# A change to a kernel

A Trainium2 kernel in raw Bass. Each change is traced through the code before it is run; then its result is given, and at the end why.

## The inputs

From the reference program:

~~~python
kernel_name = 'mk_gps_d1_gnn_r8_78e2d6'
~~~

The reference program's inputs, by name, type and shape:

~~~text
x: float32 [2500, 256]
src: int32 [42500]
dst: int32 [42500]
L0_gnn_W0: float32 [512, 256]
L0_gnn_b0: float32 [256]
L0_gnn_W1: float32 [512, 256]
L0_gnn_b1: float32 [256]
L0_gnn_W2: float32 [512, 256]
L0_gnn_b2: float32 [256]
L0_gnn_Wf: float32 [1024, 256]
L0_gnn_bf: float32 [256]
L0_mix_w_qkv: float32 [256, 768]
L0_mix_b_qkv: float32 [768]
L0_mix_kln_g: float32 [32]
L0_mix_kln_b: float32 [32]
L0_mix_vln_g: float32 [32]
L0_mix_vln_b: float32 [32]
L0_mix_w1: float32 [256, 256]
L0_mix_b1: float32 [256]
L0_mix_w2: float32 [256, 256]
L0_mix_b2: float32 [256]
L0_ffn_Wr: float32 [256, 8]
L0_ffn_br: float32 [8]
L0_ffn_ln_g: float32 [8, 256]
L0_ffn_ln_b: float32 [8, 256]
L0_ffn_W1: float32 [8, 256, 1024]
L0_ffn_b1: float32 [8, 1024]
L0_ffn_W2: float32 [8, 1024, 256]
L0_ffn_b2: float32 [8, 256]
~~~

## The kernel

This version passes the check below. Parts that the changes do not touch are left out, as marked.

~~~python
import contextlib
import numpy as np
import concourse.bass as bass
from concourse import mybir
ALU = mybir.AluOpType
ACT = mybir.ActivationFunctionType
AX_X = mybir.AxisListType.X
F32, F16 = mybir.dt.float32, mybir.dt.float16
I32, U32 = mybir.dt.int32, mybir.dt.uint32
P = 128
N = 2500
D = 256
KD = D // P
NT = (N + P - 1) // P
NP = NT * P
LAST = N - (NT - 1) * P
NC = NP // 512
# ... lines 18 to 35 stand in the diff
H = 1024
KH = H // P
TOPK = 2
# ... lines 39 to 43 left out
AT_B = NT * NP * 2
HALF = KD * NP * 2
def split_memory(mem):
    def view(off, dims, dt):
        size = 4 if dt in (F32, I32, U32) else 2
        n = int(np.prod(dims))
        v = mem[:, off // 2:(off + n * size) // 2]
        if dt != F16:
            v = v.bitcast(dt)
        if len(dims) == 2:
            v = v.rearrange("p (a b) -> p a b", b=dims[1])
        elif len(dims) == 3:
            v = v.rearrange("p (a b c) -> p a b c", b=dims[1], c=dims[2])
        elif len(dims) == 4:
            v = v.rearrange("p (a b c d) -> p a b c d", b=dims[1], c=dims[2], d=dims[3])
        return v
    return view
def build(nc, I, out):
    ctx = contextlib.ExitStack()
    with ctx:
# ... lines 64 to 66 left out
        view = split_memory(mem)
        ps = ctx.enter_context(nc.psum_tensor("ps", [P, 8, 512], F32))
        names = {}
        def S(name):
            if name not in names:
                names[name] = ctx.enter_context(nc.semaphore(name))
            return names[name]
# ... lines 74 to 76 left out
        at = view(0, [NC * NT, 512], F16)
# ... lines 78 to 91 left out
        wf3_hi = view(WR_B + 18432, [KD, D], F16)
        wf3_lo = view(WR_B + 19456, [KD, D], F16)
        w2_hi = view(WR_B + 20480, [KD, D], F16)
        w2_lo = view(WR_B + 21504, [KD, D], F16)
        m1_hi = view(WR_B + 22528, [KD, D], F16)
        m1_lo = view(WR_B + 23552, [KD, D], F16)
# ... lines 98 to 113 stand in the diff
        below = view(C_B + 1024, [P], F32)
        cols = view(C_B + 1536, [P], F32)
# ... lines 116 to 135 stand in the diff
        retb = view(C_B + 2544, [KD], F32)
        nmr = view(C_B + 2560, [NT], F32)
        std = view(C_B + 2640, [NT], F32)
        R_B = C_B + 2720 + 768
# ... lines 140 to 142 left out
        def temp(dims, dt):
            v = view(spot[0], dims, dt)
            spot[0] += -(-int(np.prod(dims)) * (2 if dt == F16 else 4) // 32) * 32
            assert spot[0] <= end[0]
            return v
# ... lines 148 to 153 left out
        wkvc = temp([KD, 512], F32)
        wq = temp([KD, D], F32)
        bkv = temp([512], F32)
        bout = temp([2, D], F32)
        msum = temp([KD, 16], F32)
        bsum = temp([16], F32)
# ... lines 160 to 171 stand in the diff
        wkv_hi = temp([KD, 512], F16)
        spot[0], end[0] = 4 * CHUNK, 5 * CHUNK
        kv_sq = temp([4, 512], F32)
# ... lines 175 to 178 left out
        w1 = temp([KD, D], F32)
        wqT = temp([KD, D + 1], F32)
        bias_kv = temp([512], F32)
        gbkv = temp([4, HC], F32)
        kvm = temp([KD, P], F32)
# ... lines 184 to 191 stand in the diff
                view(EW * e + 8192, [KH, D], F16), view(EW * e + 12288, [KH, D], F16)] for e in range(NE)]
        W1_HI, W1_LO, W2_HI, W2_LO = (i * 2048 for i in range(4))
        EWN = EW // 2
# ... lines 195 to 218 left out
        nblk, cum, cum2, base = small([NE]), small([NE]), small([NE]), small([NE])
# ... lines 220 to 251 left out
        G_BATCH, G_FOLD, G_H1, G_OUT = (8, 4, 4), (8, 4, 4), 4, 4
        OUT_BANK = (2, 3, 5)
        FOLD0 = sum(G_BATCH) * (NT // 4)
# ... lines 255 to 261 stand in the diff
            e.drain().then_inc(S("phase"), 1)
            e.wait_ge(S("phase"), 5 * NBAR_i[e])
        NBAR_i = {}
        def unsorted(e):
            return e.value_load(bad[0:1, 0:1], min_val=0, max_val=1 << 20)
# ... lines 267 to 269 left out
        HALF_LIST = [(wd_hi[:, l], wd_lo[:, l], stg[:, l, 0:2]) for l in range(3)]
# ... lines 271 to 273 left out
        def heads(v, first, n=8):
# ... lines 275 to 278 left out
        def _(sp):
            x = I["x"]
            sp.dma_start(samp_i, I["dsamp"]).then_inc(S("samp_in"), 16)
            sp.dma_start(pair, I["dpair"]).then_inc(S("pair_in"), 16)
            for q, (t0, t1) in enumerate(X_PARTS):
                sp.dma_start(acc[:, t0:t1, :], x[t0 * P:t1 * P, :].rearrange("(t p) d -> p t d", p=P)).then_inc(S(f"x_in{q}"), 16)
            sp.wait_ge(S("pad0"), 1)
            sp.dma_start(acc[0:LAST, NT - 1, :], x[(NT - 1) * P:N, :]).then_inc(S(f"x_in{len(X_PARTS) - 1}"), 16)
            sp.dma_start(wqkv, I["L0_mix_w_qkv"].rearrange("(r p) d -> p r d", p=P)).then_inc(S("wqkv_in"), 16)
            sp.dma_start(w1, I["L0_mix_w1"].rearrange("(r p) d -> p r d", p=P)).then_inc(S("w1_in"), 16)
            for l in range(3):
                sp.dma_start(stg[:, l, 0:4, :], I[f"L0_gnn_W{l}"].rearrange("(r p) d -> p r d", p=P)).then_inc(S("w_in"), 16)
                sp.dma_start(stg[:, l, 4:6, :], I["L0_gnn_Wf"][l * D:(l + 1) * D, :].rearrange("(r p) d -> p r d", p=P)).then_inc(S("w_in"), 16)
            sp.dma_start(stg3, I["L0_gnn_Wf"][3 * D:4 * D, :].rearrange("(r p) d -> p r d", p=P)).then_inc(S("w_in"), 16)
# ... lines 293 to 302 stand in the diff
            sp.dma_start(br, I["L0_ffn_br"].partition_broadcast(P)).then_inc(S("wr_in"), 16)
            for i in range(2 * NE):
                e, w = divmod(i, 2)
                if i < RAW_IN_AT:
                    sp.wait_ge(S("agg"), 2 * NC + -(-(8192 * i + 12288 + 8192) // (AT_B // NC)))
                if i == RAW_IN_AT:
                    sp.wait_ge(S("f3"), NT)
                src = (I["L0_ffn_W1"], I["L0_ffn_W2"])[w][e].rearrange("(k p) n -> p k n", p=P)
                sp.dma_start(ew_raw[i].rearrange("p (k n) -> p k n", k=(KD, KH)[w]), src).then_inc(S(f"ew_in{e}"), 16)
            barrier(sp)
            for q in range(NC):
                sp.wait_ge(S("xn2"), 4 * (q + 1))
                sp.dma_start(xrows[q * 512:(q + 1) * 512, :].rearrange("(t p) d -> p t d", p=P), xn2[:, 4 * q:4 * q + 4, :]).then_inc(S("xrows"), 16)
            sp.wait_ge(S("ew_lo"), 2 * NE)
            sp.dma_start(b2_all, I["L0_ffn_b2"].rearrange("e d -> (e d)").partition_broadcast(P)).then_inc(S("b2_in"), 16)
            barrier(sp)
            barrier(sp)
            for c in range(NC):
                for q, y_ in enumerate((y1, y2)):
                    rows = min(512, N - c * 512)
                    full = rows // P
                    r0 = q * NP + c * 512
                    sp.dma_start(y_[:, 4 * c:4 * c + full, :], yrows[r0:r0 + full * P, :].rearrange("(t p) d -> p t d", p=P)).then_inc(S(f"y_in{c}"), 16)
                    if rows % P:
                        sp.dma_start(y_[0:LAST, NT - 1, :], yrows[r0 + full * P:r0 + rows, :]).then_inc(S(f"y_in{c}"), 16)
            for c in range(NC):
                sp.wait_ge(S("final"), 4 * (c + 1))
                if c < NC - 1:
                    sp.dma_start(out[c * 512:(c + 1) * 512, :].rearrange("(t p) d -> p t d", p=P), acc[:, 4 * c:4 * c + 4, :]).then_inc(S("out"), 16)
            sp.dma_start(out[4 * (NC - 1) * P:(NT - 1) * P, :].rearrange("(t p) d -> p t d", p=P), acc[:, 4 * (NC - 1):NT - 1, :]).then_inc(S("out"), 16)
            sp.dma_start(out[(NT - 1) * P:N, :], acc[0:LAST, NT - 1, :]).then_inc(S("out"), 16)
            sp.wait_ge(S("out"), 16 * (NC + 1))
        @block.gpsimd
        def _(pool):
            pool.memset(ident, 0.0)
            pool.memset(below, 1.0)
            pool.memset(ones, 1.0)
            pool.memset(ones16, 1.0)
            pool.memset(onesq, 1.0)
            pool.memset(kv_n[:, :, D + P:D + P + 1], 1.0)
            pool.memset(kv_n[:, :, D + 2 * P + 1:D + 2 * P + 2], 1.0)
# ... lines 344 to 354 stand in the diff
            bd = blockdiag.rearrange("p (a c) -> p a c", c=HC)
            pool.affine_select(out=bd, in_=bd, compare_op=ALU.is_ge, fill=0.0, base=0,
                               pattern=[[-HC, 4], [0, HC]], channel_multiplier=1).then_inc(S("fill"), 1)
            pool.wait_ge(S("fill"), 2)
            pool.affine_select(out=bd, in_=bd, compare_op=ALU.is_ge, fill=0.0, base=HC - 1,
                               pattern=[[HC, 4], [0, HC]], channel_multiplier=-1)
# ... lines 361 to 370 stand in the diff
            pool.wait_ge(S("xn"), 1)
            pool.tensor_tensor(acc, acc, xn, ALU.add).then_inc(S("acc"), 1)
            pool.wait_ge(S("bias_in"), 16 * BIAS_DMAS)
            pool.tensor_tensor(bout[:, 0], bout[:, 0], bout[:, 1], ALU.add).then_inc(S("acc"), 1)
            pool.wait_ge(S("acc"), 2)
            pool.tensor_tensor(acc, acc, bout[:, 0:1, :].to_broadcast([P, NT, D]), ALU.add).then_inc(S("acc"), 1)
            for b in range(NT // 4):
                pool.wait_ge(S("kn"), b + 1)
                for t in range(4):
                    k3 = kv_n[:, t, 0:256].rearrange("p (h c) -> p h c", c=HC)
                    ins = pool.tensor_tensor(k3, k3, gbkv[:, 0:1, :].to_broadcast([P, HEADS, HC]), ALU.mult)
                ins.then_inc(S("kg"), 1)
                pool.wait_ge(S("kg"), b + 1)
                for t in range(4):
                    k3 = kv_n[:, t, 0:256].rearrange("p (h c) -> p h c", c=HC)
# ... lines 386 to 391 stand in the diff
                    for f in range(2):
                        n = 512 if c < NC - 1 else LASTC
                        pool.wait_ge(S("own"), 2 * NC * l + 2 * c + f + 1)
                        pool.tensor_tensor(tmp_p[:, f, 0:n], tmp_p[:, f, 0:n], has[:, c * 512:c * 512 + n], ALU.mult).then_inc(S("own_has"), 1)
            barrier(pool)
# ... lines 397 to 401 left out
            pool.iota(valid, [[0, 1]], base=0, channel_multiplier=1, allow_small_or_imprecise_dtypes=True).then_inc(S("blk"), 1)
            def gather(b):
                pool.wait_ge(S("e_turned"), b + 1)
                pool.indirect_dma_start(out=x_in[:, b % 2], out_offset=None, in_=xrows,
                                        in_offset=bass.IndirectOffsetOnAxis(ap=x_row[:, b:b + 1], axis=0)).then_inc(S(f"e_x{b % 2}"), 16)
            def scatter(b):
                pool.wait_ge(S("e_out"), b + 3)
                pool.indirect_dma_start(out=yrows, out_offset=bass.IndirectOffsetOnAxis(ap=y_row[:, b:b + 1], axis=0),
                                        in_=y_out[:, b % 2], in_offset=None).then_inc(S(f"e_y{b % 2}"), 16)
# ... lines 411 to 415 left out
            barrier(pool)
# ... lines 417 to 431 left out
            barrier(pool)
        @block.vector
        def _(v):
            steps = [0]
            def step(ins):
                steps[0] += 1
                ins.then_inc(S("v_step"), 1)
# ... lines 439 to 458 stand in the diff
                last = q == len(X_PARTS) - 1
                v.wait_ge(S(f"x_in{q}"), 32 if last else 16)
                for t in range(t0, t1 + last):
# ... lines 462 to 471 left out
            for i, (hi, lo, raw) in enumerate(HALF_LIST[:-1]):
                v.wait_ge(S("w_hi"), i + 1)
                ins = v.scalar_tensor_tensor(lo, raw, WS, hi, ALU.mult, ALU.subtract)
            ins.then_inc(S("w_lo"), 1)
            for i in range(2 * NC):
                k, c = divmod(i, NC)
                v.wait_ge(S("xt_hi"), i + 1)
                v.tensor_tensor(ht_lo[:, k, c * 512:(c + 1) * 512], ps[:, X_BANK[i % 4], :],
# ... lines 480 to 495 stand in the diff
                v.tensor_reduce(msum[:, k].rearrange("p (s h) -> p h s", s=2),
                                wqkv[:, k].rearrange("p (h s c) -> p h s c", s=3, c=HC)[:, :, 1:3, :], AX_X, ALU.add)
            step(v.tensor_reduce(bsum, bkv.rearrange("p (s c) -> p s c", c=HC), AX_X, ALU.add))
            v.tensor_scalar(msum, msum, 1.0 / HC, None, ALU.mult)
            step(v.tensor_scalar(bsum, bsum, 1.0 / HC, None, ALU.mult))
# ... lines 501 to 506 left out
            v.tensor_tensor(bias_kv.rearrange("p (s c) -> p s c", c=HC), bkv.rearrange("p (s c) -> p s c", c=HC),
                            bsum.rearrange("p (s o) -> p s o", o=1).to_broadcast([P, 16, HC]), ALU.subtract).then_inc(S("wkvc"), 1)
            hi, lo, raw = HALF_LIST[-1]
            v.wait_ge(S("w_hi"), NSPLIT)
            v.scalar_tensor_tensor(lo, raw, WS, hi, ALU.mult, ALU.subtract).then_inc(S("w_lo"), 1)
            v.wait_ge(S("colsT"), 1)
            step(v.tensor_copy(cols, ps[:, 0, 0:P]))
            v.wait_ge(S("wqT"), 1)
            for G in range(KD):
                v.tensor_copy(wqT[:, G, 0:D], ps[:, 1, G * D:(G + 1) * D])
# ... lines 517 to 539 stand in the diff
                if b:
                    v.wait_ge(S("kn"), b)
                for t in range(4):
                    ins = v.scalar_tensor_tensor(kv_z[:, t], ps[:, t, :], 1.0 / WS, bias_kv, ALU.mult, ALU.add)
# ... lines 544 to 546 left out
                v.tensor_reduce(kst, kv_sq.rearrange("p t (s c) -> p (t s) c", c=HC), AX_X, ALU.add).then_inc(S("kv_var"), 1)
# ... lines 548 to 568 left out
            v.tensor_tensor(kvm, kvt, blockdiag.rearrange("p (o c) -> p o c", o=1).to_broadcast([P, KD, P]), ALU.mult).then_inc(S("kvm"), 1)
# ... lines 570 to 581 left out
            v.tensor_tensor(b1p, ps[:, 1, 0:KD], cols[:, 102:104], ALU.add).then_inc(S("m1_lo"), 1)
            for i in range(2 * NC):
# ... lines 584 to 587 left out
                v.tensor_tensor(h1_lo[:, f, c * 512:(c + 1) * 512], h1f[:, f], h1_hi[:, f, c * 512:(c + 1) * 512], ALU.subtract).then_inc(S("h1_lo"), 1)
            v.wait_ge(S("acc"), 3)
            for t in range(NT):
                if t % 2 == 0:
# ... lines 592 to 631 stand in the diff
            v.sem_inc(S("h_lo"), 4)
            v.sem_inc(S("pre"), 2)
            barrier(v)
            def low_weights(i):
                e, w = divmod(i, 2)
# ... lines 637 to 639 left out
                v.scalar_tensor_tensor(w_e[e][2 * w + 1].rearrange("p k n -> p (k n)"), ew_raw[i], WS,
                                       w_e[e][2 * w].rearrange("p k n -> p (k n)"), ALU.mult, ALU.subtract).then_inc(S("ew_lo"), 1)
# ... lines 642 to 644 left out
            for l in range(3):
                with v.Fori(0, NC) as c:
                    for u in range(4):
# ... lines 648 to 650 left out
                        v.scalar_tensor_tensor(acc[:, bass.ds(t, 1), :], ps[:, BANK[u]:BANK[u] + 1, D:2 * D], 1.0 / WS, acc[:, bass.ds(t, 1), :], ALU.mult, ALU.add).then_inc(S("g_lo"), 1)
# ... lines 652 to 655 left out
                def new_h(c, n):
                    v.wait_ge(S("agg"), NC * l + c + 1)
                    for f in range(2):
                        i = 2 * NC * l + 2 * c + f
                        v.wait_ge(S("h_lo"), i + 3)
                        v.tensor_tensor(tmp_t[:, f:f + 1, 0:n], ps[:, bass.ds(2 * (c % 2) + f, 1), 0:n],
                                        rcnt.rearrange("p (o n) -> p o n", o=1)[:, :, bass.ds(c * 512, n)], ALU.mult).then_inc(S("mean"), 1)
# ... lines 663 to 667 left out
                    for f in range(2):
                        i = 2 * NC * l + 2 * c + f
                        v.wait_ge(S("h_hi"), i + 1)
                        v.scalar_tensor_tensor(ht_lo[:, f, bass.ds(c * 512, n)], tmp_t[:, f, 0:n], 0.0,
                                               ht_hi[:, f, bass.ds(c * 512, n)], ALU.max, ALU.subtract).then_inc(S("h_lo"), 1)
# ... lines 673 to 681 left out
            for t in range(NT + 2):
                if t < NT:
                    v.wait_ge(S("f3"), t + 1)
                    v.scalar_tensor_tensor(acc[:, t], ps[:, BANK[t % 4], 0:D], 1.0 / WS, acc[:, t], ALU.mult, ALU.add).then_inc(S("f3_acc"), 1)
# ... lines 686 to 692 left out
            barrier(v)
            v.wait_ge(S("std"), 2)
            step(v.reciprocal(rstd, std))
            v.scalar_tensor_tensor(nmr, mv[:, :, 0], -1.0, rstd, ALU.mult, ALU.mult).then_inc(S("nmr"), 1)
# ... lines 697 to 737 left out
            src, dst = tot_a, tot_b
            s_ = 1
            while s_ < NT:
                v.tensor_tensor(dst[:, s_:NT], src[:, s_:NT], src[:, 0:NT - s_], ALU.add)
                step(v.tensor_copy(dst[:, 0:s_], src[:, 0:s_]))
                src, dst = dst, src
# ... lines 744 to 859 left out
            barrier(v)
            for t in range(NT):
# ... lines 862 to 865 left out
                v.scalar_tensor_tensor(acc[0:n, t], y2[0:n, t], wgt[0:n, 1, t:t + 1], acc[0:n, t], ALU.mult, ALU.add).then_inc(S("final"), 1)
        @block.scalar
        def _(a):
            a.wait_ge(S("consts"), 1)
            rows = [(I["L0_ffn_b1"].rearrange("e (j p) -> (e j) p", p=P), 0, NE * KH),
# ... lines 871 to 879 left out
            for s_ in range(2):
                a.dma_start(bkv[:, s_ * 256:(s_ + 1) * 256].rearrange("p (h c) -> p h c", c=HC), bq[1 + s_:2 + s_, :, :].to_broadcast([P, HEADS, HC])).then_inc(S("bias_in"), 16)
            for i, n in enumerate(("kln_g", "kln_b", "vln_g", "vln_b")):
                a.dma_start(gbkv[:, i], I[f"L0_mix_{n}"].partition_broadcast(P)).then_inc(S("bias_in"), 16)
            a.dma_start(bout[:, 0], I["L0_gnn_bf"].partition_broadcast(P)).then_inc(S("bias_in"), 16)
            a.dma_start(bout[:, 1], I["L0_mix_b2"].partition_broadcast(P)).then_inc(S("bias_in"), 16)
# ... lines 886 to 888 left out
            for i, (hi, lo, raw) in enumerate(HALF_LIST[:-1]):
                if i < 3:
                    a.wait_ge(S("wd"), i + 1)
                a.activation(hi, raw, ACT.Copy, scale=WS).then_inc(S("w_hi"), 1)
            for i in range(2 * NC):
                k, c = divmod(i, NC)
                a.wait_ge(S("xt"), i + 1)
# ... lines 896 to 908 stand in the diff
                if b:
                    a.wait_ge(S("kv_var"), b)
                a.activation(kv_sq, kv_z, ACT.Square).then_inc(S("kv_sq"), 1)
                if b == 0:
                    a.wait_ge(S("keycols"), 1)
# ... lines 914 to 924 left out
            a.activation(m1_hi, ps[:, 0, :].rearrange("p (k d) -> p k d", k=KD), ACT.Copy, scale=WS).then_inc(S("m1_hi"), 1)
# ... lines 926 to 928 left out
            for i in range(2 * NC):
# ... lines 930 to 935 left out
                a.activation(h1_hi[:, f, c * 512:(c + 1) * 512], h1f[:, f], ACT.Copy).then_inc(S("h1_hi"), 1)
                if f == 1:
                    counts(H10 + G_H1 * c, G_H1)
# ... lines 939 to 954 stand in the diff
                a.wait_ge(S(f"ew_in{e}"), 32)
                if i >= 2:
                    a.wait_ge(S("ew_lo"), i - 1)
                a.activation(w_e[e][2 * w].rearrange("p k n -> p (k n)"), ew_raw[i], ACT.Copy, scale=WS).then_inc(S("ew_hi"), 1)
            for l in range(3):
                with a.Fori(0, NC) as c:
                    for u in range(4):
                        t = 4 * c + u
                        a.wait_ge(S("g"), NT * l + t + 1)
                        a.activation(g_hi[:, bass.ds(t, 1), :], ps[:, BANK[u]:BANK[u] + 1, 0:D], ACT.Copy, scale=1.0 / WS).then_inc(S("g_hi"), 1)
                def new_h(c, n):
                    for f in range(2):
# ... lines 967 to 969 left out
                        a.activation(tmp_p[:, f:f + 1, 0:n], ps[:, bass.ds(4 + 2 * (c % 2) + f, 1), 0:n], ACT.Identity,
                                     bias=cols[:, 96 + 2 * l + f:97 + 2 * l + f], scale=1.0 / WS).then_inc(S("own"), 1)
                    for f in range(2):
                        i = 2 * NC * l + 2 * c + f
                        a.wait_ge(S("pre"), i + 3)
                        a.activation(ht_hi[:, f, bass.ds(c * 512, n)], tmp_t[:, f, 0:n], ACT.Relu).then_inc(S("h_hi"), 1)
# ... lines 976 to 984 left out
            barrier(a)
# ... lines 986 to 990 left out
            for h in range(NT // 2):
# ... lines 992 to 999 left out
                a.activation(yT[:, h % 2], ps[:, h % 2, :].rearrange("p (k n) -> p k n", n=P), ACT.Copy).then_inc(S("yT_in"), 1)
# ... lines 1001 to 1007 left out
            a.sem_inc(S("e_gelu"), 2)
            barrier(a)
            a.preload_act_table(ACT.Gelu)
            def gelu(b, u):
# ... lines 1012 to 1020 left out
                a.activation(h_hi[:, u], hf[:, u], ACT.Copy).then_inc(S("e_hi"), 1)
# ... lines 1022 to 1027 left out
            a.nop()
            barrier(a)
        @block.tensor
        def _(pe):
            def three(out_, w_hi, w_lo, x_hi, x_lo, first, last):
# ... lines 1033 to 1051 stand in the diff
                if i >= 4:
                    pe.wait_ge(S("xt_lo"), i - 3)
                for q in range(4):
                    ins = pe.transpose(ps[:, X_BANK[i % 4], q * P:(q + 1) * P], xn[:, 4 * c + q, k * P:(k + 1) * P], ident)
# ... lines 1056 to 1058 left out
            pe.wait_ge(S("widx"), 1)
            pe.transpose(ps[:, 0, 0:P], stack, ident).then_inc(S("colsT"), 1)
            pe.wait_ge(S("wkvc"), 1)
            pe.wait_ge(S("bad"), 1)
            for G in range(KD):
                for k in range(KD):
# ... lines 1065 to 1086 stand in the diff
            pe.wait_ge(S("xt_lo"), 2 * NC)
            pe.wait_ge(S("w_lo"), 2)
            def keys_values(b):
# ... lines 1090 to 1097 left out
            for b in range(NT // 4 + 1):
                if b < NT // 4:
                    g0 = sum(G_BATCH) * b
# ... lines 1101 to 1103 left out
                if b:
                    pe.wait_ge(S("k_ready"), b)
                    pe.wait_ge(S("keycols"), 1)
                    for t in range(4):
                        n = P if 4 * (b - 1) + t < NT - 1 else LAST
                        first, last = b == 1 and t == 0, b == NT // 4 and t == 3
# ... lines 1110 to 1144 left out
            for t in range(NT):
                if t >= 3:
                    pe.wait_ge(S("mix_acc"), t - 2)
                for k in range(KD):
                    n = slice(t * P, (t + 1) * P)
                    ins = three(ps[:, OUT_BANK[t % 3], 0:D], h1_hi[:, k, n], h1_lo[:, k, n], w2_hi[:, k], w2_lo[:, k], k == 0, k == KD - 1)
                ins.then_inc(S("mix_out"), 1)
                if t % 2:
                    sums(OUT0 + G_OUT * (t // 2), G_OUT)
# ... lines 1154 to 1181 stand in the diff
            barrier(pe)
            for l in range(3):
                with pe.Fori(0, NC) as c:
# ... lines 1185 to 1229 left out
            barrier(pe)
# ... lines 1231 to 1309 left out
def lay_out(inputs):
    arrays = {k: np.ascontiguousarray(v) for k, v in inputs.items() if k not in ("src", "dst")}
    src, dst = np.asarray(inputs["src"]), np.asarray(inputs["dst"])
# ... lines 1313 to 1330 left out
~~~

## The check

Each version is built for the chip and then run in the instruction-level simulator with its race detector on. The run must end, and the outputs must be finite and agree with the reference within bounds. A version can fail by a data race, a semaphore race, a deadlock, NaN or inf, wrong values, a read of memory that it has not written, or a refusal by the build. The simulator fills memory that was never written with NaN and refuses most reads of bytes that still belong to an earlier tile.

## Change 1, to the kernel above

~~~diff
--- before.py
+++ after.py
@@ -18,18 +18,21 @@
 LASTC = N - (NC - 1) * 512
 E_ALL = 42500
 NOWHERE = 4095
-GW = 16
+GW = 4
 NG = NP // GW
-GB = NG // 2
 STEP = 16
-WIN = 3 * P
+WIN = P
 NWIN = 2688
 NS = NWIN // P
 EC = (E_ALL + P - 1) // P
 KEYS = NT * GW
-PASSES = (E_ALL + WIN - 1) // WIN
-GC = 512 // GW
+UNIT = 4
+NU = NG // UNIT
+UC = 512 // (UNIT * GW)
 SETS = 4
+BG = SETS * UNIT
+EA = STEP * NWIN // P
+EA_ROWS = EA // STEP
 HEADS = 8
 HC = D // HEADS
 NE = 8
@@ -98,16 +101,12 @@
         RC_B = WR_B + 24576
         rcnt = view(RC_B, [NP], F32)
         has = view(RC_B + 10240, [NP], F16)
-        src_hot = view(RC_B, [SETS // 2, P, 6], F16)
-        key_hot = view(RC_B + SETS * 768, [SETS, 3, KEYS], F16)
-        iota_key = view(RC_B + SETS * 2688, [KEYS], F16)
-        iota_p = view(RC_B + SETS * 2688 + 640, [P, 6], F16)
-        key_now = view(RC_B + SETS * 2688 + 640 + 1536, [3, SETS], F32)
-        lo_now = view(RC_B + SETS * 2688 + 640 + 1536 + SETS * 12, [SETS // 2, 6], F16)
-        assert SETS * 2688 + 640 + 1536 + SETS * 18 <= 15360
+        src_hot = [view(RC_B + 4096 * i, [BG // 2, P, 2], F16) for i in range(2)]
+        key_hot = [view(RC_B + 8192 + 2560 * i, [BG // 2, KEYS, 2], F16) for i in range(2)]
+        iota_p = view(RC_B + 13312, [P, 2], F16)
+        iota_key = view(RC_B + 13824, [KEYS, 2], F16)
         C_B = RC_B + 15360
-        cols_t = view(C_B + 2720 + 768, [6, NG], F32)
-        key_t, lo_t = cols_t[:, 0:3], cols_t[:, 3:6]
+        key_t, lo_t = (view(C_B + 2720 + 768 + 2 * NG * i, [NG], F16) for i in range(2))
         R_B0 = C_B + 2720
         ident = view(C_B, [P], F32)
         ones = view(C_B + 512, [P], F32)
@@ -116,20 +115,15 @@
         ones16 = view(C_B + 2048, [2], F16)
         mv = view(C_B + 2112, [NT, 2], F32)
         rstd = view(C_B + 2304, [NT], F32)
-        grp = view(C_B + 2400, [2], F32)
-        cnts = view(C_B + 2416, [4], F32)
-        excess = view(C_B + 2432, [2], F32)
         viol = view(C_B + 2440, [1], F32)
-        widx = view(C_B + 2448, [2], U32)
         bad = view(C_B + 2456, [1], I32)
         eps = view(C_B + 2464, [1], F32)
         iota8 = view(C_B + 2496, [NE], F32)
         onesq = view(R_B0, [P], F16)
-        any_s, any_d = view(AT_B + 2 * HALF, [WIN], I32), view(AT_B + 2 * HALF + 1536, [WIN], I32)
-        any_k, any_lo = view(AT_B + 2 * HALF + 3072, [WIN], F32), view(AT_B + 2 * HALF + 4608, [WIN], F32)
-        any_a, any_b, any_c = (view(AT_B + 2 * HALF + 6144 + 3072 * i, [2, WIN], F32) for i in range(3))
-        any_i = view(AT_B + 2 * HALF + 15360, [WIN], I32)
-        ident16 = view(AT_B + 2 * HALF + 17408, [P], F16)
+        ANY_B = AT_B + 2 * HALF
+        any_s, any_d = view(ANY_B, [EA], I32), view(ANY_B + 1344, [EA], I32)
+        any_sf, any_df, any_now = (view(ANY_B + 2688 + 1344 * i, [EA], F32) for i in range(3))
+        iota_any, any_src, any_dst = (view(ANY_B + 6720 + 1024 * i, [512], F16) for i in range(3))
         blockdiag = view(R_B0 + 256, [P], F32)
         onecol = view(C_B + 2528, [1], F32)
         b1p = view(C_B + 2536, [KD], F32)
@@ -160,12 +154,19 @@
         stack = temp([P], F32)
         samp_i = temp([NS], I32)
         samp = temp([NS], F32)
-        lt = temp([NS, NG + 2], F16)
-        bounds = temp([NG + 2], F16)
+        samp_p, samp_c = temp([NS], I32), temp([NS], I32)
+        part, chunk = temp([NS], F32), temp([NS], F32)
+        lt = temp([NS, P + 2], F16)
+        bounds = temp([P + 2], F16)
+        chunk_is, chunk_lt = temp([NS, NC], F16), temp([NS, NC], F32)
+        iota_c, before, before16 = temp([NC], F32), temp([NC], F32), temp([NC], F16)
+        gbase = temp([NC], F32)
+        cnts, excess, over = temp([2, NC], F32), temp([NC], F32), temp([1], F32)
+        widx = temp([NC], U32)
         pair = temp([EC + 1], I32)
         cmp = temp([EC], F32)
-        win_s = temp([2, WIN], I32)
-        win_d = temp([2, WIN], I32)
+        win_s = temp([NC, WIN], I32)
+        win_d = temp([NC, WIN], I32)
         spot[0], end[0] = 3 * CHUNK, 4 * CHUNK
         kv_z = temp([4, 512], F32)
         kv_n = temp([4, 514], F32)
@@ -184,8 +185,8 @@
         sk = temp([KD], F32)
         kst = temp([4, 16], F32)
         kst2 = temp([4, 16], F32)
-        ka, kb, kc, klo = (view(i * 3072, [2, WIN], F32) for i in range(4))
-        ki = view(4 * 3072, [2, WIN], I32)
+        ki = view(0, [NC, WIN], I32)
+        ka, kc, klo = (view(2560 * (i + 1), [NC, WIN], F32) for i in range(3))
         st6 = view(R_B, [NT, 6], F32)
         EW = 16384
         w_e = [[view(EW * e, [KD, H], F16), view(EW * e + 4096, [KD, H], F16),
@@ -255,7 +256,7 @@
         H10 = FOLD0 + sum(G_FOLD)
         OUT0 = H10 + G_H1 * NC
         LAST0 = OUT0 + G_OUT * (NT // 2)
-        assert H10 == 3 * GC and OUT0 % SETS == 0 and LAST0 < NG
+        assert H10 == 3 * UC and OUT0 % SETS == 0 and LAST0 < NU
         BANK = (2, 3, 0, 1)
         def barrier(e):
             NBAR_i[e] = NBAR_i.get(e, 0) + 1
@@ -293,10 +294,11 @@
             sp.dma_start(stgw2, I["L0_mix_w2"].rearrange("(r p) d -> p r d", p=P)).then_inc(S("w_in"), 16)
             barrier(sp)
             with sp.If(unsorted(sp) > 0):
-                with sp.Fori(0, PASSES) as q:
-                    sp.wait_ge(S("any_read"), q + 1)
-                    for tab, dst in ((I["srcw"], any_s), (I["dstw"], any_d)):
-                        sp.dma_start(dst[0:GB], tab[bass.ds(q * (WIN // STEP), 1), :].to_broadcast([GB, WIN])).then_inc(S("any_in"), 16)
+                for tab, dst in ((I["srcw"], any_s), (I["dstw"], any_d)):
+                    rows = tab.rearrange("(p r) w -> p r w", r=EA_ROWS)
+                    for o in range(0, EA, WIN):
+                        n = min(WIN, EA - o)
+                        sp.dma_start(dst[:, o:o + n], rows[:, o // STEP, 0:n]).then_inc(S("any_in"), 16)
             sp.nop()
             barrier(sp)
             sp.dma_start(wr, I["L0_ffn_Wr"].rearrange("(k p) e -> p k e", p=P)).then_inc(S("wr_in"), 16)
@@ -344,11 +346,12 @@
             pool.memset(blockdiag, 1.0 / N)
             pool.memset(stack, 0.0)
             pool.memset(eps, EPS).then_inc(S("fill"), 1)
-            pool.iota(bounds, [[GW, NG + 2]], base=0, channel_multiplier=0, allow_small_or_imprecise_dtypes=True)
-            pool.iota(iota_key, [[1, KEYS]], base=1, channel_multiplier=0, allow_small_or_imprecise_dtypes=True)
-            pool.iota(iota_p, [[1, P], [0, 6]], base=0, channel_multiplier=0, allow_small_or_imprecise_dtypes=True)
+            pool.iota(bounds, [[1, P + 2]], base=0, channel_multiplier=0, allow_small_or_imprecise_dtypes=True)
+            pool.iota(iota_c, [[1, NC]], base=0, channel_multiplier=0, allow_small_or_imprecise_dtypes=True)
+            pool.iota(gbase, [[512, NC]], base=0, channel_multiplier=GW, allow_small_or_imprecise_dtypes=True)
+            pool.iota(iota_key, [[1, NT], [32, GW], [0, 2]], base=0, channel_multiplier=0, allow_small_or_imprecise_dtypes=True)
+            pool.iota(iota_p, [[1, P], [0, 2]], base=0, channel_multiplier=0, allow_small_or_imprecise_dtypes=True)
             pool.iota(iota8, [[1, NE]], base=0, channel_multiplier=0, allow_small_or_imprecise_dtypes=True)
-            pool.iota(grp, [[-GW * GB, 2]], base=0, channel_multiplier=-GW, allow_small_or_imprecise_dtypes=True)
             pool.wait_ge(S("fill"), 1)
             pool.affine_select(out=ident, in_=ident, compare_op=ALU.not_equal, fill=1.0, base=0,
                                pattern=[[-1, P]], channel_multiplier=1)
@@ -361,10 +364,10 @@
             pool.affine_select(out=below, in_=below, compare_op=ALU.is_gt, fill=0.0, base=0,
                                pattern=[[1, P]], channel_multiplier=-1).then_inc(S("consts"), 1)
             pool.wait_ge(S("widx"), 1)
-            for b in range(2):
+            for b in range(NC):
                 for tab, dst in ((I["srcw"], win_s), (I["dstw"], win_d)):
-                    pool.indirect_dma_start(out=dst[0:GB, b, :], out_offset=None, in_=tab,
-                                            in_offset=bass.IndirectOffsetOnAxis(ap=widx[0:GB, b:b + 1], axis=0)).then_inc(S("win_in"), 16)
+                    pool.indirect_dma_start(out=dst[:, b, :], out_offset=None, in_=tab,
+                                            in_offset=bass.IndirectOffsetOnAxis(ap=widx[:, b:b + 1], axis=0)).then_inc(S("win_in"), 16)
             pool.wait_ge(S("w_in"), 128)
             for l in range(3):
                 pool.tensor_tensor(stg[:, l, 0:2], stg[:, l, 0:2], stg[:, l, 2:4], ALU.subtract).then_inc(S("wd"), 1)
@@ -386,6 +389,7 @@
                     ins = pool.tensor_tensor(k3, k3, gbkv[:, 1:2, :].to_broadcast([P, HEADS, HC]), ALU.add)
                 ins.then_inc(S("k_ready"), 1)
             barrier(pool)
+            pool.iota(iota_any, [[1, 512]], base=0, channel_multiplier=0, allow_small_or_imprecise_dtypes=True).then_inc(S("any_iota"), 1)
             barrier(pool)
             with pool.Fori(0, 3) as l:
                 for c in range(NC):
@@ -439,20 +443,32 @@
                 v.wait_ge(S("v_step"), steps[0])
             v.memset(acc[:, NT - 1, :], 0.0).then_inc(S("pad0"), 1)
             v.wait_ge(S("samp_in"), 16)
-            step(v.tensor_copy(samp, samp_i))
+            v.tensor_scalar(samp_p, samp_i, 2, P - 1, ALU.logical_shift_right, ALU.bitwise_and)
+            step(v.tensor_scalar(samp_c, samp_i, 9, None, ALU.logical_shift_right))
+            v.tensor_copy(part, samp_p)
+            step(v.tensor_copy(chunk, samp_c))
             v.wait_ge(S("consts"), 1)
-            for c in range(NS):
-                ins = v.tensor_scalar(lt[:, c, :], bounds, samp[:, c:c + 1], None, ALU.is_gt)
-            ins.then_inc(S("lt"), 1)
+            def across(row, n):
+                return row.rearrange("p (o n) -> p o n", o=1).to_broadcast([P, NS, n])
+            def each(col, n):
+                return col.rearrange("p (s o) -> p s o", o=1).to_broadcast([P, NS, n])
+            step(v.tensor_tensor(chunk_lt, across(iota_c, NC), each(chunk, NC), ALU.is_gt))
+            v.tensor_tensor(chunk_is, across(iota_c, NC), each(chunk, NC), ALU.is_equal)
+            step(v.tensor_reduce(before, chunk_lt.rearrange("p s c -> p c s"), AX_X, ALU.add))
+            v.tensor_copy(before16, before)
+            v.tensor_tensor(lt, across(bounds, P + 2), each(part, P + 2), ALU.is_gt).then_inc(S("lt"), 1)
+            v.tensor_scalar(iota_key, iota_key, 1.0 / 32, None, ALU.mult)
             v.wait_ge(S("pair_in"), 16)
             step(v.tensor_tensor(cmp, pair[:, 0:EC], pair[:, 1:EC + 1], ALU.is_gt))
             step(v.tensor_reduce(viol, cmp, AX_X, ALU.add))
             v.wait_ge(S("counted"), 1)
-            step(v.tensor_copy(cnts[0:GB, :], ps[0:GB, 0, 0:4]))
-            step(v.tensor_scalar(cnts[0:GB, 0:2], cnts[0:GB, 0:2], -1.0, 0.0, ALU.add, ALU.max))
-            v.tensor_copy(widx[0:GB, :], cnts[0:GB, 0:2]).then_inc(S("widx"), 1)
-            step(v.tensor_tensor(excess[0:GB, :], cnts[0:GB, 2:4], cnts[0:GB, 0:2], ALU.subtract))
-            v.tensor_scalar(excess[0:GB, :], excess[0:GB, :], float(WIN // STEP), None, ALU.is_gt).then_inc(S("excess"), 1)
+            step(v.tensor_copy(cnts, ps[:, 0, 0:2 * NC].rearrange("p (q c) -> p q c", q=2)))
+            step(v.tensor_scalar(cnts[:, 0], cnts[:, 0], -1.0, 0.0, ALU.add, ALU.max))
+            v.tensor_copy(widx, cnts[:, 0]).then_inc(S("widx"), 1)
+            step(v.tensor_tensor(excess, cnts[:, 1], cnts[:, 0], ALU.subtract))
+            step(v.tensor_scalar(excess, excess, float(WIN // STEP), None, ALU.is_gt))
+            step(v.tensor_reduce(over, excess, AX_X, ALU.add))
+            v.tensor_tensor(viol, viol, over, ALU.add).then_inc(S("excess"), 1)
             v.wait_ge(S("badsum"), 1)
             v.tensor_copy(bad[0:1, :], ps[0:1, 1, 0:1]).then_inc(S("bad"), 1)
             for q, (t0, t1) in enumerate(X_PARTS):
@@ -480,16 +496,10 @@
                                 ht_hi[:, k, c * 512:(c + 1) * 512], ALU.subtract).then_inc(S("xt_lo"), 1)
             v.wait_ge(S("w_lo"), 1)
             v.wait_ge(S("win_in"), 64)
-            g = slice(0, GB)
-            v.tensor_scalar(ki[g], win_s[g], 7, 4, ALU.logical_shift_right, ALU.logical_shift_left)
-            for b in range(2):
-                v.tensor_scalar(ka[g, b], win_d[g, b], grp[g, b:b + 1], None, ALU.add)
-            step(v.tensor_scalar(win_s[g], win_s[g], 127, None, ALU.bitwise_and))
-            v.tensor_scalar(kb[g], ka[g], 0.0, None, ALU.is_ge)
-            v.tensor_copy(klo[g], win_s[g])
-            step(v.tensor_tensor(kc[g], ki[g], ka[g], ALU.add))
-            step(v.scalar_tensor_tensor(ka[g], ka[g], float(GW), kb[g], ALU.is_lt, ALU.mult))
-            v.scalar_tensor_tensor(kc[g], kc[g], 1.0, ka[g], ALU.add, ALU.mult).then_inc(S("keys"), 1)
+            v.tensor_scalar(ki, win_s, 31 * P, None, ALU.bitwise_and)
+            step(v.tensor_tensor(ka, win_d, gbase.rearrange("p (c o) -> p c o", o=1).to_broadcast([P, NC, WIN]), ALU.subtract))
+            v.scalar_tensor_tensor(kc, ka, 32.0 * P, ki, ALU.mult, ALU.add)
+            v.tensor_tensor(klo, win_s, ki, ALU.subtract).then_inc(S("keys"), 1)
             v.wait_ge(S("wqkv_in"), 16)
             v.wait_ge(S("bias_in"), 16 * BIAS_DMAS)
             for k in range(KD):
@@ -517,23 +527,20 @@
                 ins = v.tensor_copy(wqT[:, G, D:D + 1], cols[:, 104 + G:105 + G])
             ins.then_inc(S("wqT_in"), 1)
             v.wait_ge(S("keysT"), 1)
-            v.tensor_copy(key_t, ps[:, 4, 0:3 * NG].rearrange("p (j g) -> p j g", j=3))
-            v.tensor_copy(lo_t, ps[:, 5, 0:3 * NG].rearrange("p (j g) -> p j g", j=3)).then_inc(S("keycols"), 1)
+            v.tensor_scalar(key_t[:, 0:512], ps[:, 4, :], 1.0 / (32 * P), None, ALU.mult)
+            v.tensor_scalar(key_t[:, 512:NG], ps[:, 6, 0:P], 1.0 / (32 * P), None, ALU.mult)
+            v.tensor_copy(lo_t[:, 0:512], ps[:, 5, :])
+            v.tensor_copy(lo_t[:, 512:NG], ps[:, 6, P:2 * P]).then_inc(S("keycols"), 1)
             v.wait_ge(S("keycols"), 1)
-            def hots(g0, n):
-                with v.Fori(0, n // SETS) as k:
-                    v.wait_ge(S("hot"), SETS * k + g0 + 1)
-                    cols = bass.ds(SETS * k + g0, SETS)
-                    v.tensor_copy(key_now, key_t[:, :, cols])
-                    v.tensor_copy(lo_now.rearrange("p a (u j) -> p j (a u)", j=3), lo_t[:, :, cols]).then_inc(S("cols_now"), 1)
-                    v.wait_ge(S("cols_now"), k + (g0 // SETS + 1))
-                    for u in range(SETS):
-                        if u % 2 == 0:
-                            v.wait_ge(S("grp_sum"), SETS * k + (g0 + u + 2))
-                            v.tensor_tensor(src_hot[:, u // 2], iota_p, lo_now[:, u // 2:u // 2 + 1, :].to_broadcast([P, P, 6]), ALU.is_equal)
-                        for j in range(3):
-                            ins = v.tensor_scalar(key_hot[:, u, j, :], iota_key, key_now[:, j, u:u + 1], None, ALU.is_equal)
-                        ins.then_inc(S("hot"), 1)
+            def hots(u0, n):
+                for b in range(u0 // SETS, (u0 + n) // SETS):
+                    if b >= 2:
+                        v.wait_ge(S("grp_sum"), SETS * (b - 1))
+                    lo_b, key_b = (t[:, BG * b:BG * (b + 1)].rearrange("p (k o j) -> p k o j", o=1, j=2) for t in (lo_t, key_t))
+                    v.tensor_tensor(src_hot[b % 2], iota_p.rearrange("p (o n) j -> p o n j", o=1).to_broadcast([P, BG // 2, P, 2]),
+                                    lo_b.to_broadcast([P, BG // 2, P, 2]), ALU.is_equal)
+                    v.tensor_tensor(key_hot[b % 2], iota_key.rearrange("p (o n) j -> p o n j", o=1).to_broadcast([P, BG // 2, KEYS, 2]),
+                                    key_b.to_broadcast([P, BG // 2, KEYS, 2]), ALU.is_equal).then_inc(S("hot"), 1)
             for b in range(NT // 4):
                 g0 = sum(G_BATCH) * b
                 v.wait_ge(S("kv"), b + 1)
@@ -592,40 +599,28 @@
                     hots(OUT0 + G_OUT * (t // 2), G_OUT)
                 v.wait_ge(S("mix_out"), t + 1)
                 v.scalar_tensor_tensor(acc[:, t], ps[:, OUT_BANK[t % 3], 0:D], 1.0 / WS, acc[:, t], ALU.mult, ALU.add).then_inc(S("mix_acc"), 1)
-            hots(LAST0, NG - LAST0)
+            hots(LAST0, NU - LAST0)
             barrier(v)
             with v.If(unsorted(v) > 0):
-                v.memset(at, 0.0)
-                v.tensor_copy(ident16, ident).then_inc(S("any_zero"), 1)
-                v.sem_inc(S("any_read"), 1)
+                v.wait_ge(S("any_iota"), 1)
+                v.wait_ge(S("any_in"), 6 * 16)
+                v.tensor_copy(any_sf, any_s)
+                v.tensor_copy(any_df, any_d).then_inc(S("any_step"), 1)
+                v.sem_inc(S("any_sum"), 1)
                 v.sem_inc(S("any_out"), 1)
-                with v.Fori(0, PASSES) as q:
-                    v.wait_ge(S("any_in"), 32 * (q + 1))
-                    v.wait_ge(S("any_out"), NG * q + 1)
-                    v.tensor_scalar(any_i[g], any_s[g], 7, 4, ALU.logical_shift_right, ALU.logical_shift_left)
-                    for b in range(2):
-                        v.tensor_scalar(any_a[g, b], any_d[g], grp[g, b:b + 1], None, ALU.add)
-                    v.tensor_scalar(any_s[g], any_s[g], 127, None, ALU.bitwise_and).then_inc(S("any_step"), 1)
-                    v.wait_ge(S("any_step"), 4 * q + 1)
-                    v.tensor_copy(any_k[g], any_i[g])
-                    v.tensor_copy(any_lo[g], any_s[g]).then_inc(S("any_read"), 1)
-                    v.tensor_scalar(any_b[g], any_a[g], 0.0, None, ALU.is_ge).then_inc(S("any_step"), 1)
-                    v.wait_ge(S("any_step"), 4 * q + 2)
-                    v.tensor_tensor(any_c[g], any_a[g], any_k[g].rearrange("p (o w) -> p o w", o=1).to_broadcast([GB, 2, WIN]), ALU.add).then_inc(S("any_step"), 1)
-                    v.wait_ge(S("any_step"), 4 * q + 3)
-                    v.scalar_tensor_tensor(any_a[g], any_a[g], float(GW), any_b[g], ALU.is_lt, ALU.mult).then_inc(S("any_step"), 1)
-                    v.wait_ge(S("any_step"), 4 * q + 4)
-                    v.scalar_tensor_tensor(any_c[g], any_c[g], 1.0, any_a[g], ALU.add, ALU.mult).then_inc(S("any_keys"), 1)
-                    v.wait_ge(S("any_keysT"), q + 1)
-                    v.tensor_copy(key_t, ps[:, 4, 0:3 * NG].rearrange("p (j g) -> p j g", j=3))
-                    v.tensor_copy(lo_t, ps[:, 5, 0:3 * NG].rearrange("p (j g) -> p j g", j=3)).then_inc(S("any_cols"), 1)
-                    with v.Fori(0, NG) as gi:
-                        v.wait_ge(S("any_cols"), q + 1)
-                        v.wait_ge(S("any_out"), NG * q + gi + 1)
-                        for j in range(3):
-                            v.tensor_scalar(src_hot[:, 0, :, j], iota_p[:, :, 0], lo_t[:, j, bass.ds(gi, 1)], None, ALU.is_equal)
-                            ins = v.tensor_scalar(key_hot[:, 0, j, :], iota_key, key_t[:, j, bass.ds(gi, 1)], None, ALU.is_equal)
-                        ins.then_inc(S("any_hot"), 1)
+                v.wait_ge(S("any_step"), 1)
+                with v.Fori(0, NC) as c:
+                    v.tensor_copy(any_now, any_sf).then_inc(S("any_step"), 1)
+                    with v.Fori(0, NC) as k:
+                        with v.Fori(0, EA) as e:
+                            v.wait_ge(S("any_step"), (NC + 1) * c + k + 2)
+                            v.wait_ge(S("any_sum"), (NC * EA) * c + EA * k + e + 1)
+                            v.tensor_scalar(any_src, iota_any, any_now[:, bass.ds(e, 1)], None, ALU.is_equal)
+                            v.tensor_scalar(any_dst, iota_any, any_df[:, bass.ds(e, 1)], None, ALU.is_equal).then_inc(S("any_hot"), 1)
+                        v.wait_ge(S("any_sum"), (NC * EA) * c + EA * k + EA + 1)
+                        v.tensor_copy(at[:, bass.ds(NT * c + 4 * k, 4), :], ps[:, 0:4, :]).then_inc(S("any_out"), 1)
+                        v.tensor_scalar(any_now, any_now, -512.0, None, ALU.add).then_inc(S("any_step"), 1)
+                    v.tensor_scalar(any_df, any_df, -512.0, None, ALU.add)
             v.nop()
             v.sem_inc(S("g_lo"), 4)
             v.sem_inc(S("f3_acc"), 4)
@@ -896,13 +891,12 @@
                 a.activation(ht_hi[:, k, c * 512:(c + 1) * 512], ps[:, X_BANK[i % 4], :], ACT.Copy).then_inc(S("xt_hi"), 1)
             a.wait_ge(S("wkvc"), 1)
             a.activation(HALF_LIST[-1][0], HALF_LIST[-1][2], ACT.Copy, scale=WS).then_inc(S("w_hi"), 1)
-            def counts(g0, n):
-                c = g0 // GC
-                with a.Fori(0, n // SETS) as k:
-                    for u in range(SETS):
-                        a.wait_ge(S("grp_sum"), SETS * k + (g0 + u + 1 + SETS))
-                        a.activation(at[:, c * NT:(c + 1) * NT, bass.ds(GW * SETS * k + GW * (g0 + u - c * GC), GW)],
-                                     ps[:, 6 + u % 2, 0:KEYS].rearrange("p (s d) -> p s d", d=GW), ACT.Copy).then_inc(S("grp_free"), 1)
+            def counts(u0, n):
+                for u in range(u0, u0 + n):
+                    c, o = u // UC, UNIT * GW * (u % UC)
+                    a.wait_ge(S("grp_sum"), u + 1)
+                    a.activation(at[:, c * NT:(c + 1) * NT, o:o + UNIT * GW].rearrange("p s (g d) -> p s g d", d=GW),
+                                 ps[:, 6 + u % 2, 0:UNIT * KEYS].rearrange("p (g s d) -> p s g d", g=UNIT, d=GW), ACT.Copy).then_inc(S("grp_free"), 1)
             for b in range(NT // 4):
                 g0 = sum(G_BATCH) * b
                 a.wait_ge(S("kv_z"), b + 1)
@@ -939,16 +933,7 @@
             a.wait_ge(S("h1_lo"), 2 * NC)
             for i in range(NT // 2):
                 counts(OUT0 + G_OUT * i, G_OUT)
-            counts(LAST0, NG - LAST0)
-            barrier(a)
-            with a.If(unsorted(a) > 0):
-                with a.Fori(0, PASSES) as q:
-                    for c in range(NC):
-                        with a.Fori(0, GC) as gi:
-                            a.wait_ge(S("any_sum"), NG * q + GC * c + gi + 1)
-                            a.activation(at[:, c * NT:(c + 1) * NT, bass.ds(GW * gi, GW)], ps[:, 0, 0:KEYS].rearrange("p (s d) -> p s d", d=GW),
-                                         ACT.Copy).then_inc(S("any_out"), 1)
-            a.nop()
+            counts(LAST0, NU - LAST0)
             barrier(a)
             def high_weights(i):
                 e, w = divmod(i, 2)
@@ -1033,19 +1018,15 @@
                 pe.matmul(out_, w_hi, x_hi, start=first, stop=False)
                 pe.matmul(out_, w_hi, x_lo, start=False, stop=False)
                 return pe.matmul(out_, w_lo, x_hi, start=False, stop=last)
-            pe.sem_inc(S("grp_sum"), SETS)
-            pe.sem_inc(S("grp_free"), 2)
-            pe.sem_inc(S("hot"), 1)
             pe.wait_ge(S("consts"), 1)
             pe.wait_ge(S("lt"), 1)
-            for q, lo in enumerate((0, GB, 1, GB + 1)):
+            for q in range(2):
                 for c in range(NS):
-                    ins = pe.matmul(ps[0:GB, 0, q:q + 1], lt[:, c, lo:lo + GB], ones16[:, 0:1], start=c == 0, stop=c == NS - 1)
+                    pe.matmul(ps[:, 0, NC * q:NC * (q + 1)], lt[:, c, q:q + P], chunk_is[:, c, :], start=c == 0, stop=False)
+                ins = pe.matmul(ps[:, 0, NC * q:NC * (q + 1)], onesq, before16, start=False, stop=True)
             ins.then_inc(S("counted"), 1)
             pe.wait_ge(S("excess"), 1)
-            pe.matmul(ps[0:1, 1, 0:1], ones[0:GB, 0:1], excess[0:GB, 0:1], start=True, stop=False)
-            pe.matmul(ps[0:1, 1, 0:1], ones[0:GB, 0:1], excess[0:GB, 1:2], start=False, stop=False)
-            pe.matmul(ps[0:1, 1, 0:1], ones[:, 0:1], viol, start=False, stop=True).then_inc(S("badsum"), 1)
+            pe.matmul(ps[0:1, 1, 0:1], ones[:, 0:1], viol, start=True, stop=True).then_inc(S("badsum"), 1)
             pe.wait_ge(S("xn"), 1)
             for i in range(2 * NC):
                 k, c = divmod(i, NC)
@@ -1065,22 +1046,25 @@
                     ins = pe.transpose(ps[:, 1, G * D + k * P:G * D + (k + 1) * P], wq[:, k, G * P:(G + 1) * P], ident)
             ins.then_inc(S("wqT"), 1)
             pe.wait_ge(S("keys"), 1)
-            for b in range(2):
-                for j in range(3):
-                    o = j * NG + b * GB
-                    pe.transpose(ps[:, 4, o:o + GB], kc[0:GB, b, j * P:(j + 1) * P], ident[0:GB, 0:GB])
-                    ins = pe.transpose(ps[:, 5, o:o + GB], klo[0:GB, b, j * P:(j + 1) * P], ident[0:GB, 0:GB])
+            pe.wait_ge(S("xt_lo"), 2 * NC)
+            for c in range(NC):
+                key_o, lo_o = ((4, c * P), (5, c * P)) if c < 4 else ((6, 0), (6, P))
+                pe.transpose(ps[:, key_o[0], key_o[1]:key_o[1] + P], kc[:, c], ident)
+                ins = pe.transpose(ps[:, lo_o[0], lo_o[1]:lo_o[1] + P], klo[:, c], ident)
             ins.then_inc(S("keysT"), 1)
-            def sums(g0, n):
-                with pe.Fori(0, n // SETS) as k:
-                    for u in range(SETS):
-                        pe.wait_ge(S("hot"), SETS * k + (g0 + u + 2))
-                        pe.wait_ge(S("grp_free"), SETS * k + (g0 + u + 1))
-                        for j in range(3):
-                            ins = pe.matmul(ps[:, 6 + u % 2, 0:KEYS], src_hot[:, u // 2, :, 3 * (u % 2) + j], key_hot[:, u, j, :], start=j == 0, stop=j == 2)
-                        ins.then_inc(S("grp_sum"), 1)
+            def sums(u0, n):
+                for u in range(u0, u0 + n):
+                    b, q = divmod(u, SETS)
+                    if q == 0:
+                        pe.wait_ge(S("hot"), b + 1)
+                    if u >= 2:
+                        pe.wait_ge(S("grp_free"), u - 1)
+                    for i in range(UNIT):
+                        k, j = divmod(UNIT * q + i, 2)
+                        ins = pe.matmul(ps[:, 6 + u % 2, i * KEYS:(i + 1) * KEYS], src_hot[b % 2][:, k, :, j], key_hot[b % 2][:, k, :, j], start=True, stop=True)
+                    ins.then_inc(S("grp_sum"), 1)
             def degrees(c):
-                pe.wait_ge(S("grp_free"), GC * (c + 1) + 2)
+                pe.wait_ge(S("grp_free"), UC * (c + 1))
                 for s_ in range(NT):
                     pe.matmul(ps[:, DEG_BANK[c], :], onesq, at[:, c * NT + s_, :], start=s_ == 0, stop=s_ == NT - 1)
             pe.wait_ge(S("wqT_in"), 1)
@@ -1154,28 +1138,23 @@
                 if t in (5, 9, 13):
                     degrees((t - 5) // 4)
             pe.wait_ge(S("mix_acc"), NT)
-            sums(LAST0, NG - LAST0)
+            sums(LAST0, NU - LAST0)
             degrees(3)
             degrees(4)
             barrier(pe)
             with pe.If(unsorted(pe) > 0):
-                pe.wait_ge(S("any_zero"), 1)
-                with pe.Fori(0, PASSES) as q:
-                    pe.wait_ge(S("any_keys"), q + 1)
-                    for b in range(2):
-                        for j in range(3):
-                            o = j * NG + b * GB
-                            pe.transpose(ps[:, 4, o:o + GB], any_c[0:GB, b, j * P:(j + 1) * P], ident[0:GB, 0:GB])
-                            ins = pe.transpose(ps[:, 5, o:o + GB], any_lo[0:GB, j * P:(j + 1) * P], ident[0:GB, 0:GB])
-                    ins.then_inc(S("any_keysT"), 1)
-                    for c in range(NC):
-                        with pe.Fori(0, GC) as gi:
-                            pe.wait_ge(S("any_hot"), NG * q + GC * c + gi + 1)
-                            pe.matmul(ps[:, 0, 0:KEYS].rearrange("p (s d) -> p s d", d=GW), ident16, at[:, c * NT:(c + 1) * NT, bass.ds(GW * gi, GW)], start=True, stop=False)
-                            for j in range(3):
-                                ins = pe.matmul(ps[:, 0, 0:KEYS], src_hot[:, 0, :, j], key_hot[:, 0, j, :], start=False, stop=j == 2)
+                with pe.Fori(0, NC) as c:
+                    with pe.Fori(0, NC) as k:
+                        def edges(e, first):
+                            pe.wait_ge(S("any_hot"), (NC * EA) * c + EA * k + e + 1)
+                            for i in range(4):
+                                ins = pe.matmul(ps[:, i, :], any_src[:, i * P:(i + 1) * P], any_dst, start=first, stop=False)
                             ins.then_inc(S("any_sum"), 1)
-                pe.wait_ge(S("any_out"), NG * PASSES + 1)
+                        pe.wait_ge(S("any_out"), NC * c + k + 1)
+                        edges(0, True)
+                        with pe.Fori(1, EA) as e:
+                            edges(e, False)
+                pe.wait_ge(S("any_out"), NC * NC + 1)
                 for c in range(NC):
                     degrees(c)
             pe.nop()
~~~

### Trace

1. Hunks in order.
- Constants: GW 4, NG 640, WIN 128, KEYS 80, UNIT 4, NU 160, UC 32, BG 16, EA 336.
- Hot buffers and `key_t`/`lo_t` are resized. The `any_*` views, the window temps and `ki/ka/kc/klo` are re-laid.
- Assert in units. SP unsorted branch: six loads on `any_in`.
- Pool: new iotas, five window columns instead of two, `iota_any` after the first barrier.
- Vector: counting by chunk, key arithmetic, `keysT` evacuation, `hots`, unsorted branch.
- Scalar: `counts` unrolled; the unsorted branch and lines around it removed.
- PE: counting matmuls, key transposes in banks 4, 5 and 6, `sums`, `degrees`, unsorted branch.

2. Do the views fit? `src_hot` is 8·128·2·2 = 4096 bytes each and `key_hot` is 8·80·2·2 = 2560 each, ending at 13312. `iota_p` ends at 13824 and `iota_key` at 14144, below 15360. `key_t` and `lo_t` take 1280 bytes each, 2560 in all, against 3840 before. The `any` area ends at 6720 + 3072 = 9792, below the old 17664. `kc` and `klo` end at 4·2560 = 10240, below the old 15360. These fit.

3. Does the assert hold? FOLD0 = 16·5 = 80, H10 = 96 = 3·32, OUT0 = 96 + 20 = 116 (divisible by 4), LAST0 = 156 < 160. It holds.

4. Counting. `ps[:, 0, 0:5]` and `[5:10]` each collect 21 matmuls plus `onesq` times `before16`. The second group's start clears the bank's bits after the first group has finished, and its data stays. `lt[:, c, q:q+P]` with q = 1 ends at 129 of 130. `before16` and `lt` are on VectorE; only the `lt` instruction increments, and it follows the copy. The ScalarE/VectorE queues are FIFO, and the increment comes from the later instruction. `before16` is read only after it. `chunk_is` is issued before a later `step` wait. This closes.

5. Window loads. Pool now runs `for b in range(NC)` over two tables, each `.then_inc(S("win_in"), 16)`. b = 0 gives 2 DMAs (32), b = 1 gives 64, b = 2 gives 96, b = 4 gives 160. Who waits, and for how much? VectorE still has `v.wait_ge(S("win_in"), 64)`, a context line the diff leaves alone. It was the full total of four DMAs; now it is four of ten.

6. Can another line order the remaining six? After that wait come `v.tensor_scalar(ki, win_s, 31 * P, ...)` and the subtraction from `win_d`, which read all five columns [P, 5, 128]. The nearest other waits before them are `w_lo` and the xt ones. `w_lo` follows `w_hi`, which follows `wd` from Pool. Pool issued `wd` after the DMAs in program order, but issue is not completion, and Pool's wait there is on `w_in` (SP loads). Nothing printed waits for 160. The Trainium skill's DMA page says completion is not ordered across DMAs and that increments of DMAs sharing one semaphore can fill a count meant for earlier ones. So the value 64 can be met by different mixes of the ten DMAs' increments, and columns such as b = 4 may still be in flight when read. This is a fault at the wait itself, and a missing order on `win_s`/`win_d` behind it.

7. Keys. `ki` = src & 3968, and `kc` = (dst − base)·4096 + `ki`. The scale 1/4096 gives (dst − base) + (src>>7)/32, and `iota_key` holds d + s/32 after its own scaling. For d < 4 and s < 20 this takes at most 7 bits in fp16, so it is exact. Values outside 0..3 match nothing. `klo` is src & 127, which is below 128 for the source ids. `ki` and `ka` are ordered by `step`. But `kc` is followed by `klo`, which reads only `ki`. Fine.

8. `keysT`. Banks 4 and 5 take c = 0..3, and bank 6 takes c = 4 in two halves. The wait on `xt_lo` 10 frees the banks of the x transposes. `key_t[:, 512:640]` reads bank 6 columns 0..127. Bank 6 is then used by `sums`, which waits for `hot` 1, issued after `keycols`. Closed.

9. `hots`/`sums`/`counts`. Batch 0 sets `hot` 1. Units 0 and 1 have no `grp_free` wait; unit 2 waits `grp_free` 1. Batch 2 waits `grp_sum` 4, which means batch 0 is consumed. The last batch, 39, waits 152. `counts` for u = 159 has c = 4, o = 496 and writes to 512. `degrees(4)` waits `grp_free` 160. The chunked `hots` calls are multiples of four. Four matmuls of 80 columns occupy 320 of a bank, each complete in itself. Closed.

10. Unsorted branch. `any_in` receives 2·3·16 = 96, and VectorE waits 96. The last inner trip waits `any_step` 5 + 1 at c = 0, k = 4. The increments by then are 1 + 1 + 4 = 6, which fits. Whether the branch is taken depends on `bad`.

11. Barriers. `barrier` adds 1 to `phase` and waits for `5 * NBAR_i[e]`. SP, Pool, VectorE and PE keep two barriers around the unsorted section. On ScalarE the diff removes `barrier(a)` together with the `If` and `a.nop()`, and only the context `barrier(a)` remains. How many does ScalarE have now? Printed: one here, one before the router part, one after `e_gelu`, one after the last `nop`, so four. SP has five.

12. By hand: the first barrier reaches 5. At the second, four engines raise `phase` to 9 and wait for 10. ScalarE has gone on to `a.wait_ge(S(f"ew_in{e}"), 32)`, whose loads SP issues only after its second barrier, and to `g`, which PE raises after its own. ScalarE never reaches another barrier. The run would hang for certain if it got that far. No printed line adds the missing increment.

13. Ranking. The hang sits after the h1, fold and mix phases. The `win_in` wait comes much earlier, before `keys`. With the race detector on, it is met first on every schedule. Is it seen as a semaphore race or as a data race on the windows? The wait at 64 executes before the reads of `win_s`, and ten unordered completions can satisfy it. Elsewhere the code splits such streams into separate semaphores (`x_in{q}`, `ew_in{e}`, `y_in{c}`). The semaphore race is the forecast, with the data race close behind and the missing ScalarE barrier as the fault after that.

Verdict before the run: it fails with a semaphore race (chance of passing: 2 in 100).

### Result

The version failed with a semaphore race.

~~~text
SemaphoreRace: DVE (I-895) waits for semaphore $136 win_in >= 64, which can be met by Pool (I-194) (incremented it to 16), Pool (I-197) (incremented it to 32), Pool (I-200) (incremented it to 48), Pool (I-203) (incremented it to 64) and also by Pool (I-212) (incremented it to 112), Pool (I-215) (incremented it to 128), Pool (I-218) (incremented it to 144), Pool (I-221) (incremented it to 160): on hardware the wait may pass after either.
~~~

## Trying a fix

Step 5 found the wait: DVE (I-895) stops at 64, while Pool's ten loads, up to I-221, take `win_in` to 16 · 2 · NC = 160. The wait must count all ten. Steps 11 and 12 found the lost second `barrier(a)`, restored here too.

~~~diff
--- before.py
+++ after.py
@@ -496,5 +496,5 @@
                                 ht_hi[:, k, c * 512:(c + 1) * 512], ALU.subtract).then_inc(S("xt_lo"), 1)
             v.wait_ge(S("w_lo"), 1)
-            v.wait_ge(S("win_in"), 64)
+            v.wait_ge(S("win_in"), 32 * NC)
             v.tensor_scalar(ki, win_s, 31 * P, None, ALU.bitwise_and)
             step(v.tensor_tensor(ka, win_d, gbase.rearrange("p (c o) -> p c o", o=1).to_broadcast([P, NC, WIN]), ALU.subtract))
@@ -936,4 +936,5 @@
             counts(LAST0, NU - LAST0)
             barrier(a)
+            barrier(a)
             def high_weights(i):
                 e, w = divmod(i, 2)
~~~

At 160 no `win_in` increment stays uncounted, so every window column has landed before VectorE reads it. ScalarE regains five barriers like SP, and `phase` reaches 10 before the expert loads. ScalarE's second increment comes after its own wait on the first five, so back-to-back barriers do not race. The remaining risk is a later fault in the resized buffers, the counting or left-out lines; the printed counts of `hot`, `grp_sum` and `grp_free` agree. Chance of passing: 88 in 100.

The patched version passed the check.

The run confirms that both edits together pass the check; the patched version was not run on a chip. The wait for 160 cures the fault: it asks for exactly the loads whose windows are read next, and gives up no part of the change. No run tested the second `barrier(a)` alone, so the predicted hang rests on the count of barriers.

## Why change 1 failed

A wait on a semaphore shared by several DMAs that may be in flight together proves their data only when it asks for the total of all of them. A DMA that is issued only after the wait need not be counted. The Trainium skill's page on DMA says that DMAs are not ordered by issue and that early completions on a shared semaphore can fill a count. Before the change, `range(2)` gave four loads, so 64 was that total.

The `phase` barrier needs five arrivals per round, one from each engine. Before the change ScalarE had a `barrier(a)` on each side of its unsorted branch.

A chip would be exposed too. Stale windows would give wrong edge keys (not run).

The trace in hindsight. The forecast was right. Step 5 decided it by setting 160 against the untouched 64, and step 6 showed that the `w_lo` chain orders Pool's issue but not completion. One remark in step 7 is false: `klo` does not read only `ki`, since `v.tensor_tensor(klo, win_s, ki, ALU.subtract)` reads `win_s` as well, so it too depends on the window loads. The conclusion there about the order of `kc` and `klo` still holds. The result settles step 13's doubt: the check objects at the wait, not at the reads of `win_s`.

The second fault in steps 11 and 12, four printed ScalarE barriers against SP's five, never got to run. The version before the change bears the count out: it passed, SP's five barriers are all printed, and a sixth on ScalarE would have waited for a `phase` of 30 that SP's five arrivals cannot let it reach. Step 12 has one detail wrong: the wait on `ew_in` stands inside `high_weights`, whose calls are not printed, so by the printed order the first wait that ScalarE meets after its one barrier is the one on `g`.

To carry over. When a loop that issues DMAs on one semaphore gets more trips, recount the total and compare it with every wait on that semaphore, including waits the diff leaves untouched. A wait may ask for less only where the DMAs it leaves out are ordered after it or after the increments it counts. When an engine's branch is removed, count the barriers left on that engine against the others.
